# A change to a kernel

A Trainium2 kernel in Tile for eight cores. Each change is traced through the code before it is run; then its result is given, and at the end why.

## The inputs

From the reference program:

~~~python
kernel_name = 'mk_seq_preln_d1_jaxref_r8_fae5c9'
_drawn_inputs = setup_float32
def setup_float32(seed: int=0):
    np.random.seed(seed)
    _w = jnp.asarray
    def _L0_attn_setup():
        import math
        import jax, jax.numpy as jnp
        import numpy as np
        B, T, D = (2, 256, 256)
        H = 16
        HD = D // H
        key = jax.random.key(0)
        k1, k2, k3 = jax.random.split(key, 3)
        x = jax.random.normal(k1, (B, T, D), dtype=jnp.float32)
        w_attn = jax.random.normal(k2, (D, 3 * D), dtype=jnp.float32) * (1.0 / math.sqrt(D))
        w_proj = jax.random.normal(k3, (D, D), dtype=jnp.float32) * (1.0 / math.sqrt(D))
        return {'x': x, 'w_attn': w_attn, 'w_proj': w_proj}
    _L0_attn_in = _L0_attn_setup()
    def _L0_ffn_setup():
        import jax, jax.numpy as jnp
        import numpy as np
        from jax import lax
        H = 256
        I = 128
        E = 32
        K = 4
        SH_I = 256
        EPS = 1e-06
        def _rmsnorm(x, w, eps=EPS):
            var = jnp.mean(jnp.square(x.astype(jnp.float32)), axis=-1, keepdims=True)
            return (x * lax.rsqrt(var + eps)).astype(x.dtype) * w
        key = jax.random.key(0)
        ks = jax.random.split(key, 8)
        s = lambda d: 1.0 / np.sqrt(d)
        return {'x': jax.random.normal(ks[0], (2, 256, H), jnp.float32), 'norm_w': jnp.ones((H,), jnp.float32), 'router_w': jax.random.normal(ks[1], (E, H), jnp.float32) * s(H), 'w1': jax.random.normal(ks[2], (E, H, 2 * I), jnp.float32) * s(H), 'w2': jax.random.normal(ks[3], (E, I, H), jnp.float32) * s(I), 'sg': jax.random.normal(ks[4], (H, SH_I), jnp.float32) * s(H), 'su': jax.random.normal(ks[5], (H, SH_I), jnp.float32) * s(H), 'sd': jax.random.normal(ks[6], (SH_I, H), jnp.float32) * s(SH_I)}
    _L0_ffn_in = _L0_ffn_setup()
    _d = {'L0_attn_x': _L0_attn_in['x'], 'L0_attn_w_attn': _L0_attn_in['w_attn'], 'L0_attn_w_proj': _L0_attn_in['w_proj'], 'L0_ffn_norm_w': _L0_ffn_in['norm_w'], 'L0_ffn_router_w': _L0_ffn_in['router_w'], 'L0_ffn_w1': _L0_ffn_in['w1'], 'L0_ffn_w2': _L0_ffn_in['w2'], 'L0_ffn_sg': _L0_ffn_in['sg'], 'L0_ffn_su': _L0_ffn_in['su'], 'L0_ffn_sd': _L0_ffn_in['sd']}
    _x0 = _d['L0_attn_x']
    _d['L0_attn_x'] = jax.random.normal(jax.random.fold_in(jax.random.key(0), 1), (1, 1024, 256), dtype=_x0.dtype)
    del _x0
    return _d
def setup_float32(seed=0):
    import zlib
    import numpy as np
    out = dict(_drawn_inputs(seed))
    spreads = {'L0_ffn_norm_w': (1.0, 0.2)}
    factors = {}
    for name, (base, spread) in spreads.items():
        noise = np.random.default_rng([zlib.crc32(name.encode()), seed]).standard_normal(out[name].shape)
        drawn = base * np.exp(spread * noise) if base else spread * noise
        out[name] = jnp.asarray(drawn.astype(out[name].dtype))
    for name, factor in factors.items():
        out[name] = (out[name] * factor).astype(out[name].dtype)
    return out
def setup_inputs():
    return {k: jnp.asarray(v).astype(jnp.bfloat16) for k, v in setup_float32(0).items()}
~~~

## The kernel

This version passes the check below.

~~~python
from concourse import mybir
import concourse.bass as bass
ACT = mybir.ActivationFunctionType
ALU = mybir.AluOpType
BF = mybir.dt.bfloat16
F32 = mybir.dt.float32
G8 = [list(range(8))]
E = 32
def input_shard_spec():
    return {"L0_attn_x": (None, ("core_a", "core_b", "hbm"), None)}
def kernel(tc, ins, outs):
    nc = tc.nc
    x, wat, wpr = ins["L0_attn_x"], ins["L0_attn_w_attn"], ins["L0_attn_w_proj"]
    out = outs[0]
    PE, DVE, POOL, SP = mybir.EngineType.PE, mybir.EngineType.DVE, mybir.EngineType.Pool, mybir.EngineType.SP
    ACTE = mybir.EngineType.Activation
    from contextlib import ExitStack
    with ExitStack() as es:
        cst = es.enter_context(tc.sbuf_pool(name="cst", bufs=1))
        wk = es.enter_context(tc.sbuf_pool(name="wk", bufs=1))
        rot = es.enter_context(tc.sbuf_pool(name="rot", bufs=3))
        pms = es.enter_context(tc.psum_pool(name="pms", bufs=1))
        pacc = es.enter_context(tc.psum_pool(name="pacc", bufs=1))
        es2 = es.enter_context(ExitStack())
        pbig = es2.enter_context(tc.psum_pool(name="pbig", bufs=2))
        es.enter_context(tc.manual_schedule(engines={PE, DVE, POOL, ACTE, SP}))
        xs = cst.tile([128, 256], BF, name="xs")
        nc.sync.dma_start(out=xs[:], in_=x[0])
        watt = cst.tile([128, 2, 768], BF, name="watt")
        nc.scalar.dma_start(out=watt[:], in_=wat[:, :].rearrange("(k p) c -> p k c", p=128))
        rws = cst.tile([E, 256], BF, name="rws")
        nc.sync.dma_start(out=rws[:], in_=ins["L0_ffn_router_w"][:, :])
        nw = cst.tile([128, 2], BF, name="nw")
        nc.sync.dma_start(out=nw[:], in_=ins["L0_ffn_norm_w"][:].rearrange("(k p) -> p k", p=128))
        wpro = cst.tile([128, 2, 256], BF, name="wpro")
        nc.sync.dma_start(out=wpro[:], in_=wpr[:, :].rearrange("(k p) c -> p k c", p=128))
        wd = []
        def wload(o, i, after=None):
            d = nc.sync.dma_start(out=o, in_=i)
            if after is None and len(wd) >= 10:
                after = wd[-4]
            if after is not None:
                tc.add_manual_dep(d.ins, after.ins.name, mybir.DependencyInfo(
                    mybir.DependencyClass.Sync, mybir.DependencyReason.DATA), reason="pace")
            wd.append(d)
        w1 = cst.tile([128, E + 2, 2, 256], BF, name="w1")
        w2 = cst.tile([128, E + 2, 256], BF, name="w2")
        sg = ins["L0_ffn_sg"][:, :].rearrange("(k p) (s c) -> p s k c", p=128, s=2)
        su = ins["L0_ffn_su"][:, :].rearrange("(k p) (s c) -> p s k c", p=128, s=2)
        for s in range(2):
            wload(w1[:, s, :, 0:128], sg[:, s])
            wload(w1[:, s, :, 128:256], su[:, s])
        w1v = ins["L0_ffn_w1"][:, :, :].rearrange("e (k p) c -> p e k c", p=128)
        w2v = ins["L0_ffn_w2"][:, :, :].rearrange("e p c -> p e c")
        wload(w1[:, 2:4], w1v[:, 0:2])
        wload(w2[:, 0:2, :], ins["L0_ffn_sd"][:, :].rearrange("(s p) c -> p s c", p=128))
        wsrc = cst.tile([128, 512], BF, name="wsrc")
        nc.vector.memset(wsrc[:], 0.0)
        wps = pacc.tile([128, 512], F32, name="wps", tag="macc")
        wpst = [wps]
        def warm_pe(n):
            for _ in range(n):
                nc.tensor.matmul(wpst[0][:, 0:256], wsrc[:, 0:128], wsrc[:, 0:256], start=True, stop=True)
        warm_pe(16)
        ident = cst.tile([128, 128], BF, name="ident")
        nc.gpsimd.memset(ident[:], 0.0)
        nc.gpsimd.affine_select(out=ident[:], in_=ident[:], pattern=[[-1, 128]], compare_op=ALU.not_equal,
                                fill=1.0, base=0, channel_multiplier=1)
        mhalf = cst.tile([128, 1], F32, name="mhalf")
        nc.gpsimd.memset(mhalf[:], -0.5)
        cmask = cst.tile([128, 128], BF, name="cmask")
        nc.gpsimd.memset(cmask[:], 3e38)
        nc.gpsimd.affine_select(out=cmask[:], in_=cmask[:], pattern=[[1, 128]], compare_op=ALU.is_ge,
                                fill=0.0, base=0, channel_multiplier=-1)
        hsel = cst.tile([128, 8], BF, name="hsel")
        nc.gpsimd.memset(hsel[:], 1.0)
        nc.gpsimd.affine_select(out=hsel[:], in_=hsel[:], pattern=[[-16, 8]], compare_op=ALU.is_ge,
                                fill=0.0, base=0, channel_multiplier=1)
        nc.gpsimd.affine_select(out=hsel[:], in_=hsel[:], pattern=[[16, 8]], compare_op=ALU.is_ge,
                                fill=0.0, base=15, channel_multiplier=-1)
        vaug = wk.tile([128, 8, 2, 17], BF, name="vaug")
        nc.vector.memset(vaug[:], 1.0)
        qka = wk.tile([64, 2, 8, 128], BF, name="qka")
        nc.vector.memset(qka[0:33, 1].bitcast(F32), 1.0019378662109375)
        nc.vector.memset(qka[0:33, 0], 0.0)
        warm = cst.tile([1, 1], F32, name="warm")
        nc.scalar.activation(warm[:], mhalf[0:1, :], ACT.Exp)
        def tile_on(sl, shape, dt, name):
            return wk.tile([128] + shape, dt, name=name)[sl]
        def ln_stats(src, sl, nm, mul=1.0, eps=1e-5):
            st = tile_on(sl, [6], F32, f"st{nm}")
            nc.vector.bn_stats(st, src)
            mv = tile_on(sl, [2], F32, f"mv{nm}")
            nc.vector.bn_aggr(mv, st)
            ve = tile_on(sl, [1], F32, f"ve{nm}")
            nc.vector.tensor_scalar(ve, mv[:, 1:2], mul, eps, ALU.mult, ALU.add)
            r = tile_on(sl, [1], F32, f"r{nm}")
            nc.gpsimd.tensor_tensor(r, ve, mhalf[sl, :], ALU.pow)
            return mv, r
        mv0, r0 = ln_stats(xs[:], slice(0, 128), "0")
        chunks = [(0, 4), (4, 8)]
        xrx = wk.tile([128, 256], BF, name="xrx")
        nrx = wk.tile([128, 8], BF, name="nrx")
        yr = [wk.tile([128, 2, 8, 16], BF, name=f"yr{ci}") for ci in range(2)]
        oc = [wk.tile([128, qb - qa, 256], BF, name=f"oc{ci}") for ci, (qa, qb) in enumerate(chunks)]
        cc = es.enter_context(tc.collective(
            replica_groups=G8, shared_outs=[qka[:], vaug[:], xrx[:], nrx[:]] + [t[:] for t in yr] + [t[:] for t in oc], sems=8))
        sqk, sv, sx, sy0, sy1, so0, so1, sf = cc.sems
        sy, so = (sy0, sy1), (so0, so1)
        inc = cc.remote_dma_broadcast_einops(xrx[:], xs[:], remote_sem=sx, rearrange="R (S i) d -> S (R i) d",
                                             sizes=dict(S=8))
        cc.wait_inc(sx, inc, acquire=[xrx[:]])
        xn = wk.tile([128, 256], BF, name="xn")
        nc.vector.tensor_scalar(xn[:], xs[:], mv0[:, 0:1], r0[:, 0:1], ALU.subtract, ALU.mult)
        xnT = wk.tile([128, 2, 128], BF, name="xnT")
        tp = pms.tile([128, 2, 128], BF, name="tp", tag="ms")
        for k in range(2):
            nc.tensor.transpose(tp[:, k, :], xn[:, k * 128:(k + 1) * 128], ident[:])
        nc.vector.tensor_copy(xnT[:], tp[:])
        qkp = [pbig.tile([128, 2, 128], F32, name=f"qkp{g}", tag="big") for g in range(2)]
        vp = pms.tile([128, 256], F32, name="vp", tag="gb")
        for g in range(2):
            for s in range(2):
                c0 = s * 256 + g * 128
                for k in range(2):
                    nc.tensor.matmul(qkp[g][:, s, :], watt[:, k, c0:c0 + 128], xnT[:, k, :], start=k == 0, stop=k == 1)
        for k in range(2):
            nc.tensor.matmul(vp[:], xnT[:, k, :], watt[:, k, 512:768], start=k == 0, stop=k == 1)
        qk = [wk.tile([128, 2, 128], BF, name=f"qk{g}") for g in range(2)]
        nc.vector.tensor_copy(qk[0][:], qkp[0][:])
        nc.scalar.copy(qk[1][:], qkp[1][:])
        vs = wk.tile([128, 256], BF, name="vs")
        evac = nc.vector.tensor_copy(vs[:], vp[:])
        wload(w1[:, 4:6], w1v[:, 2:4], after=evac)
        wload(w2[:, 2:4], w2v[:, 0:2])
        wload(w2[:, 4:6], w2v[:, 2:4])
        for b in range(4, E, 2):
            wload(w1[:, 2 + b:4 + b], w1v[:, b:b + 2])
            if b % 4 == 2:
                wload(w2[:, b:b + 4], w2v[:, b - 2:b + 2])
        inc = 0
        for g in range(2):
            inc += cc.remote_dma_broadcast_einops(qka[32 * g + 1:32 * g + 17], qk[g][:], remote_sem=sqk,
                                                  rearrange="R (S p) a t -> S p a R t")
        cc.wait_inc(sqk, inc, acquire=[qka[:]])
        inc = cc.remote_dma_broadcast_einops(vaug[:, :, :, 0:16], vs[:].rearrange("t (g s d) -> t g s d", g=2, s=8),
                                             remote_sem=sv, rearrange="R t g S d -> S t R g d")
        cc.wait_inc(sv, inc, acquire=[vaug[:]])
        nps = pms.tile([128, 2, 2, 8], F32, name="nps", tag="ms")
        sq = wk.tile([128, 2, 2, 128], BF, name="sq")
        for g in range(2):
            nc.vector.tensor_tensor(sq[:, g], qk[g][:], qk[g][:], ALU.mult)
            for a in range(2):
                nc.tensor.matmul(nps[:, g, a, :], sq[:, g, a, :], hsel[:], start=True, stop=True)
        nmax = wk.tile([128, 1], BF, name="nmax")
        nc.vector.tensor_reduce(nmax[:], nps[:], mybir.AxisListType.XYZ, ALU.max)
        inc = cc.remote_dma_broadcast_einops(nrx[:].rearrange("p (r f) -> p r f", f=1), nmax[:], remote_sem=sf,
                                             repeat="R p f -> S p R f")
        cc.wait_inc(sf, inc, acquire=[nrx[:]])
        rwT = cst.tile([128, 2, E], BF, name="rwT")
        tpr = pms.tile([128, 2, E], BF, name="tpr", tag="ms")
        for k in range(2):
            nc.tensor.transpose(tpr[:, k, :], rws[:, k * 128:(k + 1) * 128], ident[0:E, 0:E])
        nc.vector.tensor_copy(rwT[:], tpr[:])
        yps = {}
        sps, allpt, ran, exped, masked, summed = {}, {}, [], set(), set(), set()
        def scores(ci, kb):
            u = (ci, kb)
            qa, qb = chunks[ci]
            q0 = max(qa, kb)
            N = (qb - q0) * 128
            sp = sps[u] = pbig.tile([128, 2, 512], F32, name="sp", tag="big")
            for h in range(2):
                r = slice(32 * h, 32 * h + 17)
                nc.tensor.matmul(sp[:, h, 0:N], qka[r, 1, kb, :], qka[r, 0, q0:qb, :], start=True, stop=True)
            ran.append(u)
        def exps(ci, kb):
            u = (ci, kb)
            qa, qb = chunks[ci]
            N = (qb - max(qa, kb)) * 128
            if u not in allpt:
                allpt[u] = rot.tile([128, 2, 512], BF, name="pt", tag="pt", bufs=6)
            nc.scalar.activation(allpt[u][:, :, 0:N], sps[u][:, :, 0:N], ACT.Exp, scale=0.25)
            exped.add(u)
        def mask(ci, kb):
            u = (ci, kb)
            if kb >= chunks[ci][0]:
                nc.vector.tensor_tensor(allpt[u][:, :, 0:128], allpt[u][:, :, 0:128],
                                        cmask[:].unsqueeze(1).broadcast_to([128, 2, 128]), ALU.min)
            masked.add(u)
        def values(ci, kb):
            u = (ci, kb)
            qa, qb = chunks[ci]
            q0 = max(qa, kb)
            if ci not in yps:
                yps[ci] = pacc.tile([128, qb - qa, 2, 17], F32, name=f"yps{ci}", tag="yacc")
            for qt in range(q0, qb):
                for h in range(2):
                    nc.tensor.matmul(yps[ci][:, qt - qa, h, :], allpt[u][:, h, (qt - q0) * 128:(qt - q0 + 1) * 128],
                                     vaug[:, kb, h, :], start=kb == 0 and qt == qa and h == 0, stop=kb == qt,
                                     skip_group_check=True)
            summed.add(u)
        ys = {}
        def yout(ci):
            qa, qb = chunks[ci]
            nq = qb - qa
            rec = wk.tile([128, nq, 2, 1], F32, name=f"rec{ci}")
            nc.vector.reciprocal(rec[:], yps[ci][:, :, :, 16:17])
            y = ys[ci] = wk.tile([128, nq, 2, 16], BF, name=f"y{ci}")
            nc.vector.tensor_tensor(y[:], yps[ci][:, :, :, 0:16], rec[:].broadcast_to([128, nq, 2, 16]), ALU.mult)
        def ysend(ci):
            qa, qb = chunks[ci]
            y = ys[ci]
            inc = 0
            for g in range(2):
                inc += cc.remote_dma_broadcast_einops(yr[ci][16 * qa:16 * qb, g], y[:, :, g, :], remote_sem=sy[ci],
                                                      rearrange="R (S i) q d -> S (q i) R d", sizes=dict(S=8))
            cc.wait_inc(sy[ci], inc, acquire=[yr[ci][:]])
        def guard(step):
            if step == 3:
                red = gd["red"] = wk.tile([128, 1], BF, name="red")
                nc.vector.tensor_reduce(red[:], nrx[:], mybir.AxisListType.X, ALU.max)
            elif step == 4:
                rps = gd["rps"] = pms.tile([1, 128], F32, name="rps", tag="ms")
                nc.tensor.matmul(rps[:], gd["red"][:], ident[:], start=True, stop=True)
            elif step == 5:
                m1 = wk.tile([1, 1], F32, name="m1")
                nc.vector.tensor_reduce(m1[:], gd["rps"][:], mybir.AxisListType.X, ALU.max)
                fl = gd["fl"] = wk.tile([1, 1], mybir.dt.int32, name="fl")
                nc.vector.tensor_scalar(fl[:], m1[:], 280.0, None, ALU.is_gt)
            elif step == 6:
                gd["rv"] = nc.values_load(gd["fl"][:], engines=[PE, DVE, POOL, ACTE])
            else:
                with tc.If(gd["rv"] > 0):
                    shift()
                    for u in list(ran):
                        again(*u)
        def bank(h):
            return (pms if h == 0 else pacc).tile([128, 4, 128], F32, name=f"fb{h}", tag=("gb", "macc")[h])
        def shift():
            qmask = wk.tile([128, 128], F32, name="qmask")
            nc.gpsimd.memset(qmask[:], 3e38)
            nc.gpsimd.affine_select(out=qmask[:], in_=qmask[:], pattern=[[-1, 128]], compare_op=ALU.is_ge,
                                    fill=-1e30, base=0, channel_multiplier=1)
            mx = wk.tile([128, 2, 16], F32, name="mx")
            nc.gpsimd.memset(mx[:], -3e38)
            for h in range(2):
                r = slice(32 * h, 32 * h + 17)
                for qt in range(8):
                    for b in range(qt // 4 + 1):
                        sp = bank(b)
                        w = min(4, qt + 1 - 4 * b)
                        nc.tensor.matmul(sp[:, 0:w, :], qka[r, 0, qt, :], qka[r, 1, 4 * b:4 * b + w, :], start=True, stop=True)
                        if b == qt // 4:
                            nc.vector.tensor_tensor(sp[:, qt % 4, :], sp[:, qt % 4, :], qmask[:], ALU.min)
                        nc.vector.tensor_reduce(mx[:, b, 8 * h + qt:8 * h + qt + 1], sp[:, 0:w, :],
                                                mybir.AxisListType.XY, ALU.max)
            nc.vector.tensor_tensor(mx[:, 0], mx[:, 0], mx[:, 1], ALU.max)
            nmx = wk.tile([128, 16], BF, name="nmx")
            nc.vector.tensor_scalar(nmx[:], mx[:, 0], -1.0, None, ALU.mult)
            for h in range(2):
                for b in range(2):
                    sp = bank(b)
                    row = slice(32 * h, 32 * h + 1)
                    for t in range(4):
                        c = 8 * h + 4 * b + t
                        nc.tensor.matmul(sp[row, t, :], nmx[:, c:c + 1], ident[:], start=True, stop=True)
                    nc.vector.tensor_copy(qka[row, 0, 4 * b:4 * b + 4, :], sp[row])
        def again(ci, kb):
            u = (ci, kb)
            qa, qb = chunks[ci]
            q0 = max(qa, kb)
            n = qb - q0
            for h in range(2):
                r = slice(32 * h, 32 * h + 17)
                sp = bank(h)[:, 0:n, :] if u in exped else sps[u][:, h, 0:n * 128]
                nc.tensor.matmul(sp, qka[r, 1, kb, :], qka[r, 0, q0:qb, :], start=True, stop=True)
                if u in exped:
                    nc.scalar.activation(allpt[u][:, h, 0:n * 128], sp, ACT.Exp, scale=0.25)
            if u in masked:
                mask(*u)
            if u in summed:
                values(*u)
        gd = {}
        units = [(ci, kb) for ci, (qa, qb) in enumerate(chunks) for kb in range(qb)]
        st = [dict(), dict()]
        def pre(ci):
            c = st[ci]
            qa, qb = chunks[ci]
            T = (qb - qa) * 16
            sl = slice(16 * qa, 16 * qb)
            idt = ident[sl, sl]
            yT = wk.tile([128, 2, T], BF, name=f"yT{ci}")
            tp = pms.tile([128, 2, T], BF, name="tpy", tag="ms")
            for g in range(2):
                nc.tensor.transpose(tp[:, g, :], yr[ci][sl, g], idt)
            yield "T1"
            nc.vector.tensor_copy(yT[:], tp[:])
            yield "T1c"
            pp = pms.tile([128, 256], F32, name="pp", tag="ms")[sl]
            for g in range(2):
                nc.tensor.matmul(pp, yT[:, g, :], wpro[:, g, :], start=g == 0, stop=g == 1)
            x1 = tile_on(sl, [256], F32, f"x1{ci}")
            yield "T2"
            nc.vector.tensor_tensor(x1, pp, xrx[sl], ALU.add)
            yield "x1"
            s6 = tile_on(sl, [6], F32, f"s6{ci}")
            nc.vector.bn_stats(s6, x1)
            yield "bn"
            mv = tile_on(sl, [2], F32, f"mvc{ci}")
            nc.vector.bn_aggr(mv, s6)
            ve2 = tile_on(sl, [2], F32, f"ve2{ci}")
            r2 = tile_on(sl, [2], F32, f"r2{ci}")
            nc.vector.tensor_scalar(ve2[:, 0:1], mv[:, 1:2], 1.0 + 1e-6, 1e-11, ALU.mult, ALU.add)
            yield "ag"
            nc.gpsimd.tensor_tensor(r2[:, 0:1], ve2[:, 0:1], mhalf[sl, :], ALU.pow)
            yield "pw"
            h0 = tile_on(sl, [256], BF, f"h0{ci}")
            nc.vector.tensor_scalar(h0, x1, mv[:, 0:1], r2[:, 0:1], ALU.subtract, ALU.mult)
            yield "h0"
            tph = pms.tile([128, 2, T], BF, name="tph", tag="ms")
            for k in range(2):
                nc.tensor.transpose(tph[:, k, :], h0[:, k * 128:(k + 1) * 128], idt)
            yield "T3"
            hT = c["hT"] = wk.tile([128, 2, T], BF, name=f"hT{ci}")
            nc.vector.tensor_tensor(hT[:], tph[:], nw[:].unsqueeze(2).broadcast_to([128, 2, T]), ALU.mult)
            yield "hT"
            lp = pms.tile([128, E], F32, name="lp", tag="ms")[sl]
            for k in range(2):
                nc.tensor.matmul(lp, hT[:, k, :], rwT[:, k, :], start=k == 0, stop=k == 1)
            yield "rt"
            top = tile_on(sl, [8], F32, f"top{ci}")
            nc.vector.max(top, lp)
            nm = tile_on(sl, [1], F32, f"nm{ci}")
            nc.vector.tensor_scalar(nm, top[:, 0:1], -0.5, None, ALU.mult)
            yield "tp"
            th = tile_on(sl, [E], F32, f"th{ci}")
            nc.scalar.activation(th, lp, ACT.Tanh, bias=nm[:, 0:1], scale=0.5)
            yield "ex"
            ex = tile_on(sl, [E], F32, f"ex{ci}")
            nc.vector.tensor_scalar(ex, th, -1.0, 1.0, ALU.mult, ALU.add)
            nc.vector.reciprocal(ex, ex)
            nc.vector.scalar_tensor_tensor(ex, th, 1.0, ex, ALU.add, ALU.mult)
            gs = tile_on(sl, [1], F32, f"gs{ci}")
            gm = tile_on(sl, [E], F32, f"gm{ci}")
            nc.vector.scalar_tensor_tensor(gm, lp, top[:, 3:4], ex, ALU.is_ge, ALU.mult, accum_out=gs)
            gr = tile_on(sl, [1], F32, f"gr{ci}")
            nc.vector.reciprocal(gr, gs)
            gt = tile_on(sl, [E], BF, f"gt{ci}")
            nc.vector.tensor_scalar(gt, gm, gr[:, 0:1], None, ALU.mult)
            yield "gt"
            tg = pms.tile([E, T], BF, name="tg", tag="ms")
            nc.tensor.transpose(tg[:], gt, idt)
            yield "T5"
            gT = c["gT"] = wk.tile([E, T], BF, name=f"gT{ci}")
            nc.vector.tensor_copy(gT[:], tg[:])
            yield "gT"
            nc.gpsimd.tensor_scalar(ve2[:, 1:2], mv[:, 1:2], 1e-5, None, ALU.add)
            nc.gpsimd.tensor_tensor(r2[:, 1:2], ve2[:, 1:2], mhalf[sl, :], ALU.pow)
            res = c["res"] = tile_on(sl, [256], F32, f"res{ci}")
            nc.gpsimd.tensor_scalar(res, x1, mv[:, 0:1], r2[:, 1:2], ALU.subtract, ALU.mult)
            nc.gpsimd.tensor_tensor(res, res, x1, ALU.add)
            yield "rs"
        GE = 8
        groups = [(0, 2)] + [(e, min(GE, E + 2 - e)) for e in range(2, E + 2, GE)]
        bufs = {}
        pmoe = []
        def moe_up(g):
            ci, gi = seq[g]
            e, n = groups[gi]
            if not pmoe:
                es2.close()
                pmoe.append(es2.enter_context(tc.psum_pool(name="pmoe", bufs=2)))
            gu = [pmoe[0].tile([128, GE, 64], F32, name=f"gu{s}", tag=f"gu{s}") for s in range(2)]
            bufs[g] = dict(gu=gu)
            for s in range(2):
                for j in range(n):
                    for k in range(2):
                        nc.tensor.matmul(gu[s][:, j, :], w1[:, e + j, k, s * 128:(s + 1) * 128], st[ci]["hT"][:, k, :],
                                         start=k == 0, stop=k == 1)
        def moe_silu(g):
            n, b = groups[seq[g][1]][1], bufs[g]
            b["a"] = rot.tile([128, GE, 64], BF, name="a", tag="a", bufs=4)
            nc.scalar.activation(b["a"][:, 0:n], b["gu"][0][:, 0:n], ACT.Silu)
        def moe_gates(g):
            ci, gi = seq[g]
            e, n = groups[gi]
            b = bufs[g]
            gb = b["gb"] = pms.tile([128, GE, 64], F32, name="gb", tag="gb")
            for j in range(n):
                nc.tensor.matmul(gb[:, j, :], ident[0:E, e - 2 + j:e - 1 + j].broadcast_to([E, 128]), st[ci]["gT"][:],
                                 start=True, stop=True)
        def moe_gcopy(g):
            n, b = groups[seq[g][1]][1], bufs[g]
            b["gbs"] = rot.tile([128, GE, 64], BF, name="gbs", tag="gbs", bufs=4)
            nc.scalar.copy(b["gbs"][:, 0:n], b["gb"][:, 0:n])
        def moe_mul(g):
            n, b = groups[seq[g][1]][1], bufs[g]
            a = b["a"][:, 0:n]
            nc.vector.tensor_tensor(a, a, b["gu"][1][:, 0:n], ALU.mult)
        def moe_gmul(g):
            n, b = groups[seq[g][1]][1], bufs[g]
            a = b["a"][:, 0:n]
            nc.vector.tensor_tensor(a, a, b["gbs"][:, 0:n], ALU.mult)
        def moe_down(g):
            ci, gi = seq[g]
            a = bufs[g]["a"]
            c = st[ci]
            e, n = groups[gi]
            if gi == 0:
                c["yacc"] = pacc.tile([128, 2, 64], F32, name=f"yacc{ci}", tag="macc")
            for j in range(n):
                for d in range(2):
                    nc.tensor.matmul(c["yacc"][:, d, :], w2[:, e + j, d * 128:(d + 1) * 128], a[:, j, :],
                                     start=e + j == 0 and d == 0, stop=e + j == E + 1, skip_group_check=True)
        def fin(ci):
            c = st[ci]
            qa, qb = chunks[ci]
            nq = qb - qa
            T = nq * 16
            sl = slice(16 * qa, 16 * qb)
            yT2 = wk.tile([128, 2, T], BF, name=f"yT2{ci}")
            nc.vector.tensor_copy(yT2[:], c["yacc"][:])
            yield "f1"
            tpo = pms.tile([128, 256], BF, name="tpo", tag="ms")[sl]
            for d in range(2):
                nc.tensor.transpose(tpo[:, d * 128:(d + 1) * 128], yT2[:, d, :], ident[:])
            yield "f2"
            o = tile_on(sl, [256], BF, f"o{ci}")
            nc.vector.tensor_tensor(o, tpo, c["res"], ALU.add)
            yield "f3"
            inc = cc.remote_dma_broadcast_einops(oc[ci][:], o, remote_sem=so[ci],
                                                 repeat="R (q i) d -> S (R i) q d", sizes=dict(q=nq))
            cc.wait_inc(so[ci], inc, acquire=[oc[ci][:]])
            nc.sync.dma_start(out=out[0, qa * 128:qb * 128, :].rearrange("(q p) d -> p q d", p=128), in_=oc[ci][:])
            yield "f4"
        ng = len(groups)
        seq = [(ci, gi) for ci in range(2) for gi in range(ng)]
        unit_ops = dict(S=scores, E=exps, M=mask, V=values)
        chunk_ops = dict(n=yout, x=ysend)
        moe_ops = dict(u=moe_up, t=moe_silu, g=moe_gates, c=moe_gcopy, m=moe_mul, q=moe_gmul, d=moe_down)
        chains = {"a": pre(0), "b": pre(1), "A": fin(0), "B": fin(1)}
        def run(words):
            for w in words.split():
                if ":" in w:
                    got = next(chains[w[0]])
                    assert got == w[2:], (got, w)
                elif w[0] == "G":
                    guard(int(w[1:]))
                elif w[0] == "P":
                    nc.scalar.activation(warm[:], mhalf[0:1, :], ACT.Silu)
                elif w[0] == "W":
                    if 1 in ys and len(wpst) == 1:
                        wpst.insert(0, pacc.tile([128, 512], F32, name="wps2", tag="yacc"))
                    warm_pe(int(w[1:]))
                elif w[0] in unit_ops:
                    unit_ops[w[0]]("AB".index(w[1]), int(w[2:]))
                elif w[0] in chunk_ops:
                    chunk_ops[w[0]]("AB".index(w[1]))
                else:
                    moe_ops[w[0]](int(w[1:]))
        run("""SA0 SA1 EA0 G3 G4 G5 G6 EA1 SA2 MA0 VA0 EA2 MA1 SA3 VA1 EA3 MA2 SB0 MA3 SB1 EB0 VA2 VA3 G7 nA EB1
               SB2 xA VB0 EB2 SB3 VB1 EB3 SB4 VB2 a:T1 EB4 SB5 a:T1c VB3 a:T2 EB5 MB4 SB6 a:x1 VB4 EB6 SB7 MB5 a:bn
               VB5 EB7 MB6 P MB7 VB6 a:ag VB7 nB a:pw xB a:h0 a:T3 a:hT a:rt u0 a:tp u1 a:ex t0 a:gt m0 t1 b:T1 u2
               b:T1c m1 b:T2 t2 u3 b:x1 m2 b:bn a:T5 d0 b:ag t3 a:gT u4 b:pw m3 a:rs b:h0 g1 t4 b:T3 c1 b:hT m4
               b:rt u5 g2 b:tp u6 c2 q1 b:ex q2 b:gt g3 d1 c3 d2 t5 g4 q3 t6 b:T5 m5 d3 b:gT c4 m6 b:rs u7 q4 u8 t7
               m7 d4 g6 A:f1 t8 u9 c6 m8 g7 q6 d5 A:f2 c7 d6 A:f3 t9 q7 g8 A:f4 d7 c8 m9 g9 q8 d8 c9 q9 d9 B:f1
               B:f2 B:f3 B:f4""")
~~~

## The check

Each version is built for the chip and then run in the instruction-level simulator with its race detector on. The run must end, and the outputs must be finite and agree with the reference within bounds. A version can fail by a data race, a semaphore race, a deadlock, NaN or inf, wrong values, a read of memory that it has not written, or a refusal by the build. The simulator fills memory that was never written with NaN and refuses most reads of bytes that still belong to an earlier tile. Tile gives a tile its slot at its first write; tiles of one tag take their slots in the order in which the code first writes them, while other ready work may be reordered; a deadlock over slots is found when the kernel is built.

## Change 1, to the kernel above

~~~diff
--- before.py
+++ after.py
@@ -363,7 +363,7 @@
             yield "rs"
         GE = 8
         groups = [(0, 2)] + [(e, min(GE, E + 2 - e)) for e in range(2, E + 2, GE)]
-        bufs = {}
+        bufs = [dict() for _ in range(10)]
         pmoe = []
         def moe_up(g):
             ci, gi = seq[g]
@@ -372,7 +372,7 @@
                 es2.close()
                 pmoe.append(es2.enter_context(tc.psum_pool(name="pmoe", bufs=2)))
             gu = [pmoe[0].tile([128, GE, 64], F32, name=f"gu{s}", tag=f"gu{s}") for s in range(2)]
-            bufs[g] = dict(gu=gu)
+            bufs[g]["gu"] = gu
             for s in range(2):
                 for j in range(n):
                     for k in range(2):
@@ -459,10 +459,10 @@
                     chunk_ops[w[0]]("AB".index(w[1]))
                 else:
                     moe_ops[w[0]](int(w[1:]))
-        run("""SA0 SA1 EA0 G3 G4 G5 G6 EA1 SA2 MA0 VA0 EA2 MA1 SA3 VA1 EA3 MA2 SB0 MA3 SB1 EB0 VA2 VA3 G7 nA EB1
-               SB2 xA VB0 EB2 SB3 VB1 EB3 SB4 VB2 a:T1 EB4 SB5 a:T1c VB3 a:T2 EB5 MB4 SB6 a:x1 VB4 EB6 SB7 MB5 a:bn
-               VB5 EB7 MB6 P MB7 VB6 a:ag VB7 nB a:pw xB a:h0 a:T3 a:hT a:rt u0 a:tp u1 a:ex t0 a:gt m0 t1 b:T1 u2
-               b:T1c m1 b:T2 t2 u3 b:x1 m2 b:bn a:T5 d0 b:ag t3 a:gT u4 b:pw m3 a:rs b:h0 g1 t4 b:T3 c1 b:hT m4
-               b:rt u5 g2 b:tp u6 c2 q1 b:ex q2 b:gt g3 d1 c3 d2 t5 g4 q3 t6 b:T5 m5 d3 b:gT c4 m6 b:rs u7 q4 u8 t7
-               m7 d4 g6 A:f1 t8 u9 c6 m8 g7 q6 d5 A:f2 c7 d6 A:f3 t9 q7 g8 A:f4 d7 c8 m9 g9 q8 d8 c9 q9 d9 B:f1
-               B:f2 B:f3 B:f4""")
+        run("""SA0 EA0 G3 MA0 SA1 G4 EA1 SA2 EA2 G5 SA3 MA1 VA0 MA2 G6 VA1 EA3 G7 SB0 VA2 MA3 VA3 nA SB1 EB0 EB1
+               SB2 EB2 VB0 SB3 VB1 xA a:T1 a:T1c SB4 EB3 a:T2 SB5 EB4 a:x1 SB6 EB5 a:bn EB6 SB7 EB7 MB4 a:ag a:pw
+               MB6 VB2 a:h0 VB3 VB4 a:T3 MB5 MB7 VB5 VB6 a:hT a:rt VB7 a:tp P u0 nB xB a:ex t0 a:gt u1 W1 a:T5 m0
+               a:gT d0 b:T1 b:T1c t1 g1 c1 u2 m1 b:T2 g2 t2 q1 u3 b:x1 c2 g3 d1 b:bn b:ag t3 m2 b:pw b:h0 b:T3 c3
+               m3 g4 b:hT q3 a:rs q2 u4 b:rt u5 t4 t5 c4 b:tp m4 d2 m5 d3 b:ex u6 u7 b:gt t6 q4 t7 m6 b:T5 d4 b:gT
+               m7 g6 c6 u8 g7 A:f1 c7 u9 q6 g8 q7 t8 m8 d5 c8 t9 d6 g9 c9 q8 A:f2 m9 d7 d8 q9 A:f3 b:rs d9 B:f1
+               B:f2 B:f3 A:f4 B:f4""")
~~~

### Trace

1. The diff, in order.
   - Hunk 1: `bufs = [dict() for _ in range(10)]` replaces the empty dict. Python only.
   - Hunk 2: `bufs[g]["gu"] = gu` replaces the assignment of a fresh dict. Python only.
   - Hunk 3: a new word string. It reorders the work on PE, VectorE and ScalarE. Touched are tags `big` (2 slots), `pt` (6), `ms` (1), `gb` (1), `macc` (1), `yacc` (1), `gu0`/`gu1` (2 each), `a` (4), `gbs` (4), the position of `tc.If`, and the place in the string of the sends on `sy` and `so`. The word `W1` is new; it allocates `wps2` in tag `yacc`.

2. Hunks 1 and 2. `seq` has 2 x 5 entries: `groups` is (0,2) followed by e = 2, 10, 18, 26, so g runs 0..9 and ten dicts suffice. Each `u` runs before the `t`, `m` and `g` of the same group that use its dict. No device instruction changes. Closed.

3. Completeness and chain order. S, E, M and V cover A0..A3 and B0..B7 (M only B4..B7 for chunk B, the diagonal blocks). Chain `a` runs T1 T1c T2 x1 bn ag pw h0 T3 hT rt tp ex gt T5 gT rs; `b` likewise, with `b:rs` late; `A` and `B` run f1..f4. The assert `got == w[2:]` holds throughout.

4. Tag `big`, two slots. SA2 needs EA0, SA3 needs EA1, SB0 needs EA2, SB1 needs EA3. SB2 needs EB0, and "SB1 EB0 EB1 SB2" supplies it. SB3 needs EB1, SB4 needs EB2, SB5 needs EB3, SB6 needs EB4, SB7 needs EB5; each is earlier in the string. Can the guard extend a life? At `G7`, `ran` is A0..A3 and all four are in `exped`, so `again` takes `bank(h)` and never `sps[u]`. Closed.

5. Tag `pt`, six slots. EA0..EA3, EB0 and EB1 fill them. EB2 needs A0 free: VA0 is before it, and so is the guard's reuse of A0. EB3 needs VA1, EB4 VA2, EB5 VA3, EB6 VB0, EB7 VB1. VB1 is written before `xA`, well ahead of EB7. B2..B7 then live together, exactly six, until VB2..VB7. Closed.

6. Masks before sums. MA0 precedes VA0, MA1 VA1, MA2 VA2, MA3 VA3. For B: "MB4 ... MB6 VB2 ... VB3 VB4 ... MB5 MB7 VB5 VB6 ... VB7". Each diagonal block is exponentiated and masked before its sum. VB0 carries the only `start` of chunk B and is first.

7. The guard's new place. Is the redo still complete if taken? At G7 `masked` = {A0,A1,A2} and `summed` = {A0,A1}. `again` rewrites all four exponentials, masks three, and sums two. A0's `start` clears the bank's bits, as the Trainium skill's PSUM page describes for the first matmul of a group, so A1 adds onto fresh sums. MA3, VA2 and VA3 follow outside. All B scores come after `shift` rewrites the `qka` rows. `fl` is written at G5 and loaded at G6; `rps` is written at G4 and read at G5. The result is right on both branches.

8. Tag `ms`, one slot. Writers and last readers in order: `rps` G4/G5; `tpy` a:T1/a:T1c; `pp` a:T2/a:x1; `tph` a:T3/a:hT; `lp` a:rt/a:gt (`gm` reads `lp`); `tg` a:T5/a:gT; then b:T1/T1c, b:T2/x1, b:T3/hT, b:rt/gt, b:T5/gT; then A:f2/A:f3 and B:f2/B:f3. Does any writer come inside another's life? Between a:rt and a:gt the words are VB7, a:tp, P, u0, nB, xB, a:ex, t0; none writes `ms`. Between b:rt and b:gt are u5, t4, t5, c4, b:tp, m4, d2, m5, d3, b:ex, u6, u7; none either. Closed.

9. `W1`, the new PE work. `1 in ys` is true since `nB` ran, and `len(wpst) == 1`, so `wps2` is created in `yacc`. A [128,512] F32 tile is 2048 bytes per partition, one bank; `yps1` was 544 bytes padded to one bank, so no bank is added: ms, gb, macc, yacc, plus four for `pmoe`, make eight. The operands `wsrc` were zeroed by `nc.vector.memset(wsrc[:], 0.0)`. Could PE write the bank while VectorE still reads `yps1`? The slot passes only after both reads in `yout(1)` (`rec` and `y`) complete. Can that wait close a cycle? VectorE reaches nB after a:tp; it needs a:rt and VB7 from PE, both before W1 on PE. No cycle. Nothing reads `wps2`, and no later tile wants `yacc`.

10. `pbig` to `pmoe`. `u0` calls `es2.close()`. EB7 is earlier, so every score tile has its last reader in the program already. a:hT also precedes u0. Closed.

11. `gu` slots. u(g) needs t(g-2) and m(g-2).
   - u2: t0 and m0 earlier. u3: t1, m1. u4: t2, m2. u5: t3, m3, and `b:hT` is before it.
   - u6: t4, m4. u7: t5, m5, in "t4 t5 c4 b:tp m4 d2 m5 d3 b:ex u6 u7".
   - u8: t6, m6. u9: t7, m7.

12. Tag `a`, four slots: t4 needs d0, t5 d1, t6 d2, t7 d3, t8 d4, t9 d5. "t8 m8 d5 c8 t9" puts d5 just ahead of t9, and d5 needs only m5, so ScalarE waits on work that does not wait on t9. Closed.

13. Gates. `gb`: every g is followed by its c before the next g, including "c3 m3 g4" and "c8 t9 d6 g9". `gbs`: c6 needs q1, c7 q3, c8 q2, c9 q4; all earlier. g1 follows a:gT, g6 follows b:gT. q3 precedes q2, but they touch different tiles. Each q follows its own t, m and c, and each gated d follows its q: d2 after q2, d4 after q4, d8 after q8, d9 after q9.

14. `macc`. `yacc0` starts at d0; d1..d4 follow. A:f1 comes after d4 and before d5, which starts `yacc1`. B:f1 follows d9. W1 writes `wps2`, not `wps`, so it does not interrupt `macc`.

15. Collectives. xA follows nA, a:T1 follows xA; xB follows nB, b:T1 follows xB. PE now waits for `yr[0]` earlier, directly after xA. The senders depend on nA and on work before it, which needs nothing after a:T1 on any core, so no cross-core cycle forms. `sy0`, `sy1`, `so0` and `so1` each have one `cc.wait_inc`. A:f4 moves behind B:f3; it only reads `o0`, which has a name of its own. `b:rs`, on GpSimd, moves late in the string but is before B:f3, which reads `c["res"]`. Its operands are SBUF tiles.

16. `P` now runs between a:tp and the a:ex Tanh, writing `warm`, which nothing reads; at most this costs a table switch.

17. Weighing. No slot order inverts and no producer moves behind its reader. The riskiest new access is the W1 write into the `yacc` bank; the slot rule, with nB earlier on VectorE, closes it. The tightest slot is a for t9, closed by d5 before it. The unseen collective implementation leaves some doubt, but every send keeps its semaphore and wait. The forecast is a pass.

Verdict before the run: it passes the check (chance of passing: 91 in 100).

### Result

The version passed the check.

## Why change 1 passed

A near version deadlocked:

~~~text
concourse.bass_interp.DeadlockException: Deadlock detected!
Tile yps1_324 (needed by I-325, InstMatmult from kernel.py::199) is waiting for a slot of tag 'yacc' of pool 'pacc' (bufs=1); all of that tag's slots are held by yps0_285.
If the tiles on a line above must be live at the same time, raise bufs= for their tag or give some of them another tag.
Core 0, ins I-326, InstMatmult from kernel.py::199 deadlocked waiting for instruction I-325, InstMatmult from kernel.py::199 to start in instruction I-326
Core 0, ins I-327, InstMatmult from kernel.py::199 deadlocked waiting for instruction I-326, InstMatmult from kernel.py::199 to start in instruction I-327
[cut]
~~~

From that version to this one:

~~~diff
--- before.py
+++ after.py
@@ -364,5 +364,5 @@
         GE = 8
         groups = [(0, 2)] + [(e, min(GE, E + 2 - e)) for e in range(2, E + 2, GE)]
-        bufs = {}
+        bufs = [dict() for _ in range(10)]
         pmoe = []
         def moe_up(g):
@@ -373,5 +373,5 @@
                 pmoe.append(es2.enter_context(tc.psum_pool(name="pmoe", bufs=2)))
             gu = [pmoe[0].tile([128, GE, 64], F32, name=f"gu{s}", tag=f"gu{s}") for s in range(2)]
-            bufs[g] = dict(gu=gu)
+            bufs[g]["gu"] = gu
             for s in range(2):
                 for j in range(n):
@@ -460,9 +460,9 @@
                 else:
                     moe_ops[w[0]](int(w[1:]))
-        run("""G3 SA0 SA1 EA0 EA1 MA0 SA2 MA1 EA2 G4 MA2 VA0 SA3 VA1 SB0 EA3 VA2 MA3 EB0 VA3 nA SB1 VB0 SB2 EB1 SB3
-               G5 xA EB2 a:T1 EB3 SB4 a:T1c a:T2 a:x1 SB5 EB4 VB1 VB2 a:bn SB6 EB5 EB6 SB7 EB7 MB4 VB3 a:ag MB5 MB6
-               a:pw a:h0 VB4 P MB7 VB5 VB6 a:T3 VB7 a:hT nB a:rt a:tp a:ex G6 xB u0 t0 a:gt u1 b:T1 m0 b:T1c t1
-               b:T2 m1 u2 b:x1 t2 a:T5 d0 b:bn a:gT b:ag m2 g1 u3 b:pw c1 g2 b:h0 b:T3 q1 b:hT d1 c2 a:rs q2 b:rt
-               b:tp t3 b:ex g3 d2 m3 b:gt u4 c3 t4 g4 u5 b:T5 t5 c4 q3 m4 m5 b:gT d3 q4 u6 t6 g6 d4 c6 u7 t7 m6 g7
-               c7 u8 b:rs m7 g8 u9 q6 A:f1 t8 c8 m8 d5 A:f2 g9 t9 q7 q8 A:f3 d6 d7 c9 d8 m9 q9 d9 A:f4 B:f1 B:f2
-               B:f3 B:f4 G7""")
+        run("""SA0 EA0 G3 MA0 SA1 G4 EA1 SA2 EA2 G5 SA3 MA1 VA0 MA2 G6 VA1 EA3 G7 SB0 VA2 MA3 VA3 nA SB1 EB0 EB1
+               SB2 EB2 VB0 SB3 VB1 xA a:T1 a:T1c SB4 EB3 a:T2 SB5 EB4 a:x1 SB6 EB5 a:bn EB6 SB7 EB7 MB4 a:ag a:pw
+               MB6 VB2 a:h0 VB3 VB4 a:T3 MB5 MB7 VB5 VB6 a:hT a:rt VB7 a:tp P u0 nB xB a:ex t0 a:gt u1 W1 a:T5 m0
+               a:gT d0 b:T1 b:T1c t1 g1 c1 u2 m1 b:T2 g2 t2 q1 u3 b:x1 c2 g3 d1 b:bn b:ag t3 m2 b:pw b:h0 b:T3 c3
+               m3 g4 b:hT q3 a:rs q2 u4 b:rt u5 t4 t5 c4 b:tp m4 d2 m5 d3 b:ex u6 u7 b:gt t6 q4 t7 m6 b:T5 d4 b:gT
+               m7 g6 c6 u8 g7 A:f1 c7 u9 q6 g8 q7 t8 m8 d5 c8 t9 d6 g9 c9 q8 A:f2 m9 d7 d8 q9 A:f3 b:rs d9 B:f1
+               B:f2 B:f3 A:f4 B:f4""")
~~~

The easiest break is the place of `G7`. Its `tc.If` body calls `again` for every unit in `ran`, and `if u in summed: values(*u)` writes `yps[ci]` again. Tag `yacc` has one slot, and `yps0` lives until the last instruction that touches it, the guarded redo included. That Tile reserves for an arm whether or not it is taken is inferred from the code and the message.

Here "EA3 G7 SB0 VA2 MA3 VA3 nA" puts the guard before `nA` and before `VB0`, the first write of `yps1`. At `G7`, `ran` is A0..A3 and `summed` is {A0, A1}, so the arm touches `yps0` and never `yps1`. `nA` is then its last reader, and `VB0` comes after.

The near version has "VA3 nA SB1 VB0" but ends with `G7`. By then all twelve units are in `ran` and `summed`, so the arm writes `yps0` after `VB0` needs the slot. PE meets `VB0` first. The message says this: `yps1_324` waits on tag `yacc`, held by `yps0_285`. The dict hunks emit no instruction and do not bear on this slot, but the new string needs them: `g4` comes before `u4`, so `moe_gates(4)` would raise a Python `KeyError` on the old empty `bufs`.

The later user of the slot, `wps2`, comes after `nB`, and no guard follows.

On a chip. No chip run of this version is shown, and a pass in the simulator leaves that open.

The trace in hindsight. The forecast was right. Step 7 decided it: its {A0,A1} for `summed` shows what the guard touches. But no step drew from it that `yps0` must be free before `VB0`; step 9 treats only `yps1` to `wps2`, and step 17 ranks `W1` and the `a` slot above the guard.

Step 2 is false in "Each `u` runs before the `t`, `m` and `g` of the same group": the string has "m3 g4 b:hT q3 a:rs q2 u4", and only the list of dicts filled in place lets `moe_gates(4)` run before `moe_up(4)`. Step 12 is false in "d5 needs only m5": `d5` also first writes `yacc1` in the one-slot tag `macc`, so it waits for the copy in `A:f1`. Its conclusion holds. Step 15 is false in "it only reads `o0`": `A:f4` also pushes into every core's `oc0` and starts the output DMA. The pass settles the doubt about the collective's build and simulation only.

To carry over. When a reordering moves a conditional redo that rewrites earlier tiles, list every earlier tile its arm touches at the new place, and check for each tag that these tiles, held until the redo, together with the tiles first written before the redo that are live with them, never outnumber the tag's slots (`bufs`).
